# Re-timed slot table for the pipelined second stage, with a two-half `wrest` buffer between Vector and Pool

A Trainium2 kernel in raw Bass, reviewed for correctness before it was run.

## The reference

~~~python
import numpy as np
import jax
import jax.numpy as jnp
def _softmax(x, axis=-1):
    return jax.nn.softmax(x, axis=axis)
def _gelu(x):
    return jax.nn.gelu(x, approximate=True)
def _silu(x):
    return jax.nn.silu(x)
def _sigmoid(x):
    return jax.nn.sigmoid(x)
def _layernorm(x, axis=-1, eps=1e-5):
    m = jnp.mean(x, axis=axis, keepdims=True)
    v = jnp.var(x, axis=axis, keepdims=True)
    return (x - m) / jnp.sqrt(v + eps)
def _scatter_add(tgt, idx, src, axis=0):
    return tgt.at[idx].add(src)
def _segment_sum(src, seg, n):
    return jax.ops.segment_sum(src, seg, n)
kernel_name = 'mk_conv_preact_d2_conv_nchw256_cce28f'
def setup_inputs(seed: int = 0):
    np.random.seed(seed)
    _w = jnp.asarray
    def _rec_inputs():
        import jax
        import jax.numpy as jnp
        _gk = jax.random.key(seed)
        x = -0.0003929 + 0.9999 * jax.random.normal(jax.random.fold_in(_gk, 1), (4, 256, 128, 128), jnp.float32)
        return x
    x = _rec_inputs()
    def _L0_conv_setup():
        import jax, jax.numpy as jnp
        import numpy as np
        GROUP = 256
        K = 3
        EPS = 1e-05
        key = jax.random.key(seed)
        k1, k2 = jax.random.split(key, 2)
        n, c, h, w = (4, 256, 128, 128)
        Ck = c // GROUP
        oc = Ck * K * K
        x = jax.random.normal(k1, (n, c, h, w), jnp.float32)
        w_conv = jax.random.normal(k2, (oc, c), jnp.float32) * 0.02
        gamma = jnp.ones((oc,), jnp.float32)
        beta = jnp.zeros((oc,), jnp.float32)
        return {'x': x, 'w_conv': w_conv, 'gamma': gamma, 'beta': beta}
    _L0_conv_all = _L0_conv_setup()
    _L0_conv_in = {k: v for k, v in _L0_conv_all.items() if k in ('w_conv', 'gamma', 'beta', )}
    del _L0_conv_all
    def _L1_conv_setup():
        import jax, jax.numpy as jnp
        from jax import lax
        import numpy as np
        B_, C_, H_, W_ = (4, 256, 64, 64)
        DM = C_ // 4
        DI = 2 * DM
        NS = 16
        KC = 4
        RK = max(1, DM // 16)
        EPS = 1e-05
        def layernorm(x, g, b):
            m = jnp.mean(x, -1, keepdims=True)
            v = jnp.mean(jnp.square(x - m), -1, keepdims=True)
            return (x - m) * lax.rsqrt(v + EPS) * g + b
        def mamba(x, W_in, W_conv, b_conv, W_xproj, W_dt, b_dt, A_log, D_par, W_outp):
            Bt, L, _ = x.shape
            xz = x @ W_in.T
            xc, z = (xz[..., :DI], xz[..., DI:])
            xt = jnp.transpose(xc, (0, 2, 1))
            xt = lax.conv_general_dilated(xt, W_conv, (1,), [(KC - 1, 0)], feature_group_count=DI)
            xc = jax.nn.silu(jnp.transpose(xt + b_conv[None, :, None], (0, 2, 1)))
            x_dbl = xc @ W_xproj.T
            dt = jax.nn.softplus(x_dbl[..., :RK] @ W_dt.T + b_dt)
            Bm = x_dbl[..., RK:RK + NS]
            Cm = x_dbl[..., RK + NS:]
            A = -jnp.exp(A_log)
            a = jnp.exp(dt[..., None] * A)
            bx = dt[..., None] * Bm[:, :, None, :] * xc[..., None]
            def step(h, inp):
                a_t, b_t, c_t = inp
                h = a_t * h + b_t
                y = jnp.einsum('bdn,bn->bd', h, c_t)
                return (h, y)
            h0 = jnp.zeros((Bt, DI, NS), x.dtype)
            _, ys = lax.scan(step, h0, (jnp.swapaxes(a, 0, 1), jnp.swapaxes(bx, 0, 1), jnp.swapaxes(Cm, 0, 1)))
            y = jnp.swapaxes(ys, 0, 1) + xc * D_par
            y = y * jax.nn.silu(z)
            return y @ W_outp.T
        key = jax.random.key(seed)
        ks = jax.random.split(key, 16)
        r = lambda i, shape, s=0.02: jax.random.normal(ks[i], shape, jnp.float32) * s
        return dict(x=jax.random.normal(ks[0], (B_, C_, H_, W_), jnp.float32), g_norm=jnp.ones((C_,), jnp.float32), b_norm=jnp.zeros((C_,), jnp.float32), g_norm1=jnp.ones((DM,), jnp.float32), b_norm1=jnp.zeros((DM,), jnp.float32), W_in=r(1, (2 * DI, DM)), W_conv=r(2, (DI, 1, KC), 0.1), b_conv=r(3, (DI,)), W_xproj=r(4, (RK + 2 * NS, DI)), W_dt=r(5, (DI, RK), 0.1), b_dt=r(6, (DI,)), A_log=jnp.tile(jnp.log(jnp.arange(1, NS + 1, dtype=jnp.float32)), (DI, 1)), D_par=jnp.ones((DI,), jnp.float32), W_outp=r(7, (DM, DI)), skip_scale=jnp.ones((1,), jnp.float32), W_fc1=r(8, (4 * DM, DM)), b_fc1=jnp.zeros((4 * DM,), jnp.float32), W_fc2=r(9, (DM, 4 * DM)), b_fc2=jnp.zeros((DM,), jnp.float32), W_out=r(10, (C_, C_)), bn_g=jnp.ones((C_,), jnp.float32), bn_b=jnp.zeros((C_,), jnp.float32), bn_mean=jnp.zeros((C_,), jnp.float32), bn_var=jnp.ones((C_,), jnp.float32))
    _L1_conv_all = _L1_conv_setup()
    _L1_conv_in = {k: v for k, v in _L1_conv_all.items() if k in ('g_norm', 'b_norm', 'g_norm1', 'b_norm1', 'W_in', 'W_conv', 'b_conv', 'W_xproj', 'W_dt', 'b_dt', 'A_log', 'D_par', 'W_outp', 'skip_scale', 'W_fc1', 'b_fc1', 'W_fc2', 'b_fc2', 'W_out', 'bn_g', 'bn_b', 'bn_mean', 'bn_var', )}
    del _L1_conv_all
    return {
        "x": x,
        "L0_conv_w_conv": _L0_conv_in["w_conv"],
        "L0_conv_gamma": _L0_conv_in["gamma"],
        "L0_conv_beta": _L0_conv_in["beta"],
        "L1_conv_g_norm": _L1_conv_in["g_norm"],
        "L1_conv_b_norm": _L1_conv_in["b_norm"],
        "L1_conv_g_norm1": _L1_conv_in["g_norm1"],
        "L1_conv_b_norm1": _L1_conv_in["b_norm1"],
        "L1_conv_W_in": _L1_conv_in["W_in"],
        "L1_conv_W_conv": _L1_conv_in["W_conv"],
        "L1_conv_b_conv": _L1_conv_in["b_conv"],
        "L1_conv_W_xproj": _L1_conv_in["W_xproj"],
        "L1_conv_W_dt": _L1_conv_in["W_dt"],
        "L1_conv_b_dt": _L1_conv_in["b_dt"],
        "L1_conv_A_log": _L1_conv_in["A_log"],
        "L1_conv_D_par": _L1_conv_in["D_par"],
        "L1_conv_W_outp": _L1_conv_in["W_outp"],
        "L1_conv_skip_scale": _L1_conv_in["skip_scale"],
        "L1_conv_W_fc1": _L1_conv_in["W_fc1"],
        "L1_conv_b_fc1": _L1_conv_in["b_fc1"],
        "L1_conv_W_fc2": _L1_conv_in["W_fc2"],
        "L1_conv_b_fc2": _L1_conv_in["b_fc2"],
        "L1_conv_W_out": _L1_conv_in["W_out"],
        "L1_conv_bn_g": _L1_conv_in["bn_g"],
        "L1_conv_bn_b": _L1_conv_in["bn_b"],
        "L1_conv_bn_mean": _L1_conv_in["bn_mean"],
        "L1_conv_bn_var": _L1_conv_in["bn_var"],
    }
def reference(x, L0_conv_w_conv, L0_conv_gamma, L0_conv_beta, L1_conv_g_norm, L1_conv_b_norm, L1_conv_g_norm1, L1_conv_b_norm1, L1_conv_W_in, L1_conv_W_conv, L1_conv_b_conv, L1_conv_W_xproj, L1_conv_W_dt, L1_conv_b_dt, L1_conv_A_log, L1_conv_D_par, L1_conv_W_outp, L1_conv_skip_scale, L1_conv_W_fc1, L1_conv_b_fc1, L1_conv_W_fc2, L1_conv_b_fc2, L1_conv_W_out, L1_conv_bn_g, L1_conv_bn_b, L1_conv_bn_mean, L1_conv_bn_var):
    import jax
    import jax.numpy as jnp
    def _L0_conv_ref(x, w_conv, gamma, beta):
        import jax, jax.numpy as jnp
        import numpy as np
        GROUP = 256
        K = 3
        EPS = 1e-05
        n, c, h, w = x.shape
        Ck = c // GROUP
        kk = K * K
        xp = x.reshape(n, c, 16, h // 16, 16, w // 16).mean(axis=(3, 5))
        sigma = jnp.einsum('oc,nchw->nohw', w_conv, xp)
        mu = sigma.mean(axis=(0, 2, 3), keepdims=True)
        var = sigma.var(axis=(0, 2, 3), keepdims=True)
        sigma = (sigma - mu) * jax.lax.rsqrt(var + EPS) * gamma[None, :, None, None] + beta[None, :, None, None]
        xpad = jnp.pad(x, ((0, 0), (0, 0), (1, 1), (1, 1)))
        patches = jnp.stack([xpad[:, :, i:i + h, j:j + w] for i in range(K) for j in range(K)], axis=2)
        xg = patches.reshape(n, GROUP, Ck, kk, h * w)
        sg = sigma.reshape(n, Ck, kk, 16 * 16).transpose(0, 3, 1, 2)
        out = jnp.einsum('ngkps,ngkp->ngks', xg, sg)
        return out.reshape(n, c, h, w)
    def _L1_conv_ref(x, g_norm, b_norm, g_norm1, b_norm1, W_in, W_conv, b_conv, W_xproj, W_dt, b_dt, A_log, D_par, W_outp, skip_scale, W_fc1, b_fc1, W_fc2, b_fc2, W_out, bn_g, bn_b, bn_mean, bn_var):
        import jax, jax.numpy as jnp
        from jax import lax
        import numpy as np
        B_, C_, H_, W_ = (4, 256, 64, 64)
        DM = C_ // 4
        DI = 2 * DM
        NS = 16
        KC = 4
        RK = max(1, DM // 16)
        EPS = 1e-05
        def layernorm(x, g, b):
            m = jnp.mean(x, -1, keepdims=True)
            v = jnp.mean(jnp.square(x - m), -1, keepdims=True)
            return (x - m) * lax.rsqrt(v + EPS) * g + b
        def mamba(x, W_in, W_conv, b_conv, W_xproj, W_dt, b_dt, A_log, D_par, W_outp):
            Bt, L, _ = x.shape
            xz = x @ W_in.T
            xc, z = (xz[..., :DI], xz[..., DI:])
            xt = jnp.transpose(xc, (0, 2, 1))
            xt = lax.conv_general_dilated(xt, W_conv, (1,), [(KC - 1, 0)], feature_group_count=DI)
            xc = jax.nn.silu(jnp.transpose(xt + b_conv[None, :, None], (0, 2, 1)))
            x_dbl = xc @ W_xproj.T
            dt = jax.nn.softplus(x_dbl[..., :RK] @ W_dt.T + b_dt)
            Bm = x_dbl[..., RK:RK + NS]
            Cm = x_dbl[..., RK + NS:]
            A = -jnp.exp(A_log)
            a = jnp.exp(dt[..., None] * A)
            bx = dt[..., None] * Bm[:, :, None, :] * xc[..., None]
            def step(h, inp):
                a_t, b_t, c_t = inp
                h = a_t * h + b_t
                y = jnp.einsum('bdn,bn->bd', h, c_t)
                return (h, y)
            h0 = jnp.zeros((Bt, DI, NS), x.dtype)
            _, ys = lax.scan(step, h0, (jnp.swapaxes(a, 0, 1), jnp.swapaxes(bx, 0, 1), jnp.swapaxes(Cm, 0, 1)))
            y = jnp.swapaxes(ys, 0, 1) + xc * D_par
            y = y * jax.nn.silu(z)
            return y @ W_outp.T
        B, C, H, W = x.shape
        L = H * W
        x_flat = jnp.transpose(x.reshape(B, C, L), (0, 2, 1))
        x_norm = layernorm(x_flat, g_norm, b_norm)
        chunks = x_norm.reshape(B, L, 4, DM)
        xs = jnp.transpose(chunks, (2, 0, 1, 3)).reshape(4 * B, L, DM)
        ym = mamba(xs, W_in, W_conv, b_conv, W_xproj, W_dt, b_dt, A_log, D_par, W_outp)
        yn = layernorm(ym, g_norm1, b_norm1)
        yn = jax.nn.gelu(yn @ W_fc1.T + b_fc1, approximate=False) @ W_fc2.T + b_fc2
        ym = yn + skip_scale * xs
        ym = ym.reshape(4, B, L, DM)
        xi = jnp.transpose(ym, (1, 3, 0, 2)).reshape(B, C, H, W)
        y = jnp.einsum('bchw,oc->bohw', xi, W_out)
        scale = bn_g * lax.rsqrt(bn_var + EPS)
        y = y * scale[None, :, None, None] + (bn_b - bn_mean * scale)[None, :, None, None]
        return jax.nn.silu(y)
    def _gn(v, G=32, eps=1e-5):
        B_, C_, H_, W_ = v.shape
        g = v.reshape(B_, G, C_ // G, H_, W_)
        m = jnp.mean(g, axis=(2, 3, 4), keepdims=True)
        s = jnp.var(g, axis=(2, 3, 4), keepdims=True)
        return ((g - m) / jnp.sqrt(s + eps)).reshape(v.shape)
    def _ln_c(v, eps=1e-6):
        m = jnp.mean(v, axis=1, keepdims=True)
        s = jnp.var(v, axis=1, keepdims=True)
        return (v - m) / jnp.sqrt(s + eps)
    def _ln_t(v, eps=1e-5):
        m = jnp.mean(v, axis=-1, keepdims=True)
        s = jnp.var(v, axis=-1, keepdims=True)
        return (v - m) / jnp.sqrt(s + eps)
    def _to_tokens(v):
        B_, C_, H_, W_ = v.shape
        return v.reshape(B_, C_, H_ * W_).transpose(0, 2, 1)
    def _from_tokens(t, like):
        B_, C_, H_, W_ = like.shape
        return t.transpose(0, 2, 1).reshape(B_, C_, H_, W_)
    x = x + _L0_conv_ref(_gn(x), L0_conv_w_conv, L0_conv_gamma, L0_conv_beta)
    x = x + _L1_conv_ref(_gn(x), L1_conv_g_norm, L1_conv_b_norm, L1_conv_g_norm1, L1_conv_b_norm1, L1_conv_W_in, L1_conv_W_conv, L1_conv_b_conv, L1_conv_W_xproj, L1_conv_W_dt, L1_conv_b_dt, L1_conv_A_log, L1_conv_D_par, L1_conv_W_outp, L1_conv_skip_scale, L1_conv_W_fc1, L1_conv_b_fc1, L1_conv_W_fc2, L1_conv_b_fc2, L1_conv_W_out, L1_conv_bn_g, L1_conv_bn_b, L1_conv_bn_mean, L1_conv_bn_var)
    return x
_drawn_inputs = setup_inputs
def setup_inputs(seed=0):
    import zlib
    import numpy as np
    out = dict(_drawn_inputs(seed))
    spreads = {'L0_conv_gamma': (1.0, 0.2),
     'L0_conv_beta': (0.0, 0.1),
     'L1_conv_g_norm': (1.0, 0.6),
     'L1_conv_b_norm': (0.0, 0.8),
     'L1_conv_g_norm1': (1.0, 0.6),
     'L1_conv_b_norm1': (0.0, 0.8),
     'L1_conv_D_par': (1.0, 0.6),
     'L1_conv_b_fc1': (0.0, 0.8),
     'L1_conv_b_fc2': (0.0, 0.8),
     'L1_conv_bn_g': (1.0, 0.6),
     'L1_conv_bn_b': (0.0, 0.53),
     'L1_conv_bn_mean': (0.0, 0.456),
     'L1_conv_bn_var': (1.0, 0.6)}
    factors = {'L1_conv_W_in': 8.0,
     'L1_conv_W_conv': 8.0,
     'L1_conv_b_conv': 8.0,
     'L1_conv_W_xproj': 8.0,
     'L1_conv_W_dt': 8.0,
     'L1_conv_b_dt': 31.798,
     'L1_conv_A_log': 8.0,
     'L1_conv_W_outp': 8.0,
     'L1_conv_W_fc1': 8.0,
     'L1_conv_W_fc2': 8.0}
    for name, (base, spread) in spreads.items():
        noise = np.random.default_rng([zlib.crc32(name.encode()), seed]).standard_normal(out[name].shape)
        drawn = base * np.exp(spread * noise) if base else spread * noise
        out[name] = jnp.asarray(drawn.astype(out[name].dtype))
    for name, factor in factors.items():
        out[name] = (out[name] * factor).astype(out[name].dtype)
    return out
~~~

## The kernel before

This version passed the check below.

Parts that the change does not touch are left out, as marked.

~~~python
from contextlib import ExitStack
import concourse.bass as bass
from concourse import mybir
F32 = mybir.dt.float32
BF16 = mybir.dt.bfloat16
ALU = mybir.AluOpType
ACT = mybir.ActivationFunctionType
AX = mybir.AxisListType
NB, CH, HH, WW = 4, 256, 128, 128
HW = HH * WW
P = 128
NJ = CH // P
NI = NB * NJ
KK = 9
EPS = 1e-5
DM, DI, NS, KC, RK = 64, 128, 16, 4, 4
T = 512
NU = NB * HW // T
UPB = HW // T
NQ = 2 * NS
PX = 2048
NP = HW // PX
PR = PX // WW
PE_TAPS = (0, 1, 2, 3)
DVE_TAPS = (4, 5, 6, 7, 8)
RING = 4
EXP_LN = "natural_log_exp_and_others"
LEAD_B, LEAD_C, LEAD_EXP, LEAD_CC, LEAD_DRV, LAG = 2, -1, 4, -1, 1, 6
DEEP = 8
ADDED = (2, 6, 10, 14)
F_Z, F_ZC, F_CONV, F_SILU, F_DT, F_DTV, F_E, F_BC = 9, 10, 12, 17, 18, 19, 20, 20
F_W, F_LN, F_REST, F_HI, F_RES, F_MID, F_LO, F_DTU = 21, 22, 22, 21, 22, 23, 24, 24
B_OUTP, B_YMC, B_YSQ, B_YVAR, B_YRSTD, B_YN = 10, 11, 12, 13, 14, 15
B_FC1, B_FC1C, B_GELU, B_FC2, B_XI, B_XK = 24, 25, 29, 31, 32, 33
U_LOADX, U_WOUT, U_FIN, U_RES = 2, 33, 36, 38
U_HAT, U_MEAN, U_CEN, U_SQ, U_VAR, U_RSTD, U_XN, U_SHIFT = 34, 35, 36, 37, 38, 39, 40, 41
def split_slot(slot):
    return slot // (2 * NQ), slot % (2 * NQ)
def build(nc, x, w_conv, gamma, beta, g_norm, b_norm, g_norm1, b_norm1, W_inT, W_cv, b_conv, W_xp, W_xpT, W_dtT,
          b_dt, A_log, D_par, W_outpT, skip, W_fc1T, b_fc1, W_fc2T, b_fc2, W_outT, bn_g, bn_b, bn_m, bn_v, out):
    with ExitStack() as ctx:
        def sb(name, shape, dt=F32):
            return ctx.enter_context(nc.sbuf_tensor(name, shape, dt))
        def sem(name):
            return ctx.enter_context(nc.semaphore(name))
        PS = ctx.enter_context(nc.psum_tensor("PS", [P, 8, 512], F32))
        x1s = nc.dram_tensor("x1_scratch", (NU, P, NJ, T), F32, kind="Internal").ap()
        AW = 4096 + 3 * 8 * T + 6 * T
        XR0, XR1 = 18 * WW, 18 * 130
        arena = sb("arena", [P, AW])
        xa = [arena[:, i * PX:(i + 1) * PX] for i in range(4)]
        xb = [arena[:, i * XR0:(i + 1) * XR0].rearrange("p (r c) -> p r c", c=WW) for i in range(2)]
        o = 2 * XR0
        xh = [arena[:, o + i * XR1:o + (i + 1) * XR1].rearrange("p (r c) -> p r c", c=130) for i in range(2)]
        o += 2 * XR1
        x1t = [arena[:, o + i * PX:o + (i + 1) * PX] for i in range(2)]
        assert o + 2 * PX <= AW
        def ring(k):
            return arena[:, k * RING * T:(k + 1) * RING * T].rearrange("p (r t) -> p r t", t=T)
        drive, csb = [ring(k) for k in range(2)]
        o = 2 * RING * T
        decay, hst, prod = [arena[:, o + k * DEEP * T:o + (k + 1) * DEEP * T].rearrange("p (r t) -> p r t", t=T)
                            for k in range(3)]
        o += 3 * DEEP * T
        xres = arena[:, o:o + 2 * T]
        gel = [arena[:, o + 2 * T:o + 4 * T], arena[:, o + 4 * T:o + 6 * T]]
        assert o + 6 * T <= AW
        ident = sb("ident", [P, P])
        grp8 = sb("grp8", [P, P])
        ones = sb("ones", [P, P])
        mean256 = sb("mean256", [P, P])
        half64 = sb("half64", [P, P])
        sel = sb("sel", [3 * 2 * NS, 2 * NS, P], BF16)
        zrow = sb("zrow", [P, 130])
        wcT = sb("wcT", [P, NJ, KK])
        gam = sb("gam", [P, KK])
        bet = sb("bet", [P, KK])
        cvr = sb("cvr", [P, KC, P])
        wconv = sb("wconv", [P, 2, KC // 2, P])
        win = sb("win", [P, 2 * DI])
        wxp = sb("wxp", [RK, P])
        wdt = sb("wdt", [RK, P])
        wdx = sb("wdx", [P, P])
        wbc = sb("wbc", [P, 3 * 2 * NS])
        wop = sb("wop", [P, DM])
        wsum = sb("wsum", [P, 1])
        wfc1r = sb("wfc1r", [P, 4 * DM])
        wfc1 = sb("wfc1", [P, 4 * DM])
        wfc2 = sb("wfc2", [P, 2, DM])
        wout = sb("wout", [P, NJ, CH])
        cols = sb("cols", [P, 40])
        (c_bconv, c_bdt, c_D, c_skip, c_b2, c_g1, c_b1, c_eps, c_one) = [cols[:, i:i + 1] for i in range(9)]
        c_bfc1, c_gn, c_bn, c_bng, c_bnb, c_bnm, c_bnv = [cols[:, 10 + 2 * i:12 + 2 * i] for i in range(7)]
        c_scale, c_shift, c_tmp = [cols[:, 24 + 2 * i:26 + 2 * i] for i in range(3)]
        c_bf = cols[:, 30:32]
        aneg = sb("aneg", [P, NS])
        keep = sb("keep", [P, NU])
        keepc = sb("keepc", [P, 1])
        pooled = arena[:, 4 * PX:4 * PX + NI * 256].rearrange("p (i w) -> p i w", i=NI)
        bnst = sb("bnst", [P, 32, 6])
        mvt = sb("mvt", [P, 2])
        mv = sb("mv", [P, NI, 2])
        st = sb("st", [P, 8, NI])
        coef = sb("coef", [P, 2, NI])
        coefU = sb("coefU", [P, NU, 4])
        sg = sb("sg", [P, NI, KK])
        sgd = sb("sgd", [P, NI, KK])
        sq9 = sb("sq9", [P, NI, KK])
        s9 = sb("s9", [P, 4, KK])
        w9 = sb("w9", [P, NI * KK])
        dgw = sb("dgw", [P, 2, len(PE_TAPS), P])
        init = sb("init", [P, 4 * NS])
        xl = sb("xl", [P, 2 * T])
        xhat = sb("xhat", [P, NJ, T])
        fin = sb("fin", [P, NJ, T])
        rstd = sb("rstd", [P, T])
        xn = sb("xn", [P, NJ, 2, 3 + T])
        c_kb = sb("c_kb", [P, NJ])
        xk = sb("xk", [P, NJ, T])
        xi = sb("xi", [P, NJ, T])
        xc = sb("xc", [P, 2, 2 * T])
        sz = sb("sz", [P, 2, 2 * T])
        dt = sb("dt", [P, 2, 2 * T])
        du = sb("du", [P, 2, 2 * T])
        rlu = sb("rlu", [P, 2 * T])
        vab = sb("vab", [P, 2 * T])
        res3 = sb("res3", [DM, 2 * T])
        spl = sb("spl", [3 * 2 * NS, 2, 2 * T], BF16)
        ytmp = sb("ytmp", [P, T])
        yz = sb("yz", [P, 2, T])
        ymc = sb("ymc", [P, T])
        ysq = sb("ysq", [P, T])
        yrs = ysq
        yn = sb("yn", [P, T])
        wlog = sb("wlog", [P, 2 * T])
        sq = wlog[:, :].rearrange("p (j t) -> p j t", j=NJ)
        wrest = sb("wrest", [P, T])
        s_w = sem("weights_loaded")
        s_cst = sem("constants_made")
        s_za = sem("fill_done")
        s_aload = [sem(f"a_loaded{i}") for i in range(4)]
        s_aused = sem("a_used")
        s_dv = sem("dve_step")
        s_gp = sem("gn_to_pe")
        s_pg = sem("pe_to_gn")
        s_ga = sem("gn_to_act")
        s_ag = sem("act_to_gn")
        s_prep = sem("weights_ready")
        s_an = sem("a_negated")
        s_pp = sem("prep_from_pe")
        s_bload = [sem(f"b_loaded{i}") for i in range(2)]
        s_bused = sem("b_used")
        s_hat = sem("padded_ready")
        s_htap = sem("padded_used_dve")
        s_taps = sem("pe_taps_done")
        s_tapr = sem("pe_taps_read")
        s_diag = sem("diag_ready")
        s_x1 = sem("x1_ready")
        s_st = sem("x1_stored")
        s_x1free = sem("x1_buffer_free")
        u_free = sem("u_result_buffer_free")
        s_bst = sem("b_step")
        s_coef = sem("coefs_ready")
        s_c = sem("stage_c_start")
        s_mv = sem("statistics_kept")
        s_keep = sem("keep_copied")
        q_b, q_c, q_exp, q_cc = sem("q_B_ready"), sem("q_C_ready"), sem("q_decay_ready"), sem("q_C_copied")
        q_drv, q_scan, q_prod, q_sum = sem("q_drive_ready"), sem("q_scanned"), sem("q_product_ready"), sem("q_summed")
        k_y, k_yz = sem("k_y_read"), sem("k_yz_ready")
        u_xl, u_hat, u_mean, u_cen = sem("u_x_loaded"), sem("u_hat"), sem("u_mean"), sem("u_centred")
        u_sq, u_var, u_rstd, u_xg, u_xn = sem("u_sq"), sem("u_var"), sem("u_rstd"), sem("u_xg"), sem("u_xn")
        u_ln, u_hist = sem("u_lnvar"), sem("u_hist")
        q_add, u_shift, p_w, p_rest, p_dtin = (sem("q_added"), [sem(f"u_shifted{j}") for j in range(NJ)], sem("p_1_plus_e"), sem("p_log_rest"),
                                               sem("p_dt_first_part"))
        u_wout, u_fin, u_res, u_xr, u_out = (sem("u_wout"), sem("u_fin"), sem("u_res"), sem("u_xres_loaded"),
                                             sem("u_stored"))
        p_z, p_zc, p_conv, p_silu = sem("p_z"), sem("p_z_copied"), sem("p_conv"), sem("p_silu")
        p_rl = sem("p_dt_positive")
        p_dt, p_dtv, p_ln, p_e, p_dts, p_u = (sem("p_dt"), sem("p_dt_read"), sem("p_ln"), sem("p_e"), sem("p_dt_sum"),
                                              sem("p_u"))
        p_bc, p_h, p_r, p_m, p_l = sem("p_bc"), sem("p_hi"), sem("p_rest"), sem("p_mid"), sem("p_lo")
        p_op, p_ymc, p_ysq, p_yvar, p_yln, p_yrs, p_yn = [sem(f"p_{n}") for n in
                                                         ("outp", "ymc", "ysq", "yvar", "yln", "yrs", "yn")]
        p_f1, p_f1c, p_gel, p_f2, p_xi, p_xk = [sem(f"p_{n}") for n in
                                                       ("fc1", "fc1_copied", "gelu", "fc2", "xi", "xk")]
        xv = x.rearrange("b c h w -> (b c) (h w)")
        xrow = x.rearrange("b c h w -> (b c) h w")
        outv = out.rearrange("b (j p) h w -> b p j (h w)", p=P)
        NW = 27
        block = ctx.enter_context(nc.Block())
        def wait(eng, s, v):
            if isinstance(v, int) and v <= 0:
                return
# ... lines 194 to 256 left out
        def _(pool):
            fills = [(ident, 0.0), (grp8, 1 / 8), (ones, 1.0), (mean256, 1 / CH), (half64, 1 / DM), (sel, 0.0),
                     (zrow, 0.0), (keep, 1.0)]
            for tile, v in fills:
                pool.memset(tile[:], v).then_inc(s_za, 1)
            pool.wait_ge(s_za, len(fills))
            pool.affine_select(out=ident[:, :], in_=ident[:, :], compare_op=ALU.not_equal, fill=1.0, base=0,
                               pattern=[[-1, P]], channel_multiplier=1).then_inc(s_cst, 1)
            k = len(fills)
            for tile, g in ((grp8, 8), (half64, DM)):
                v = tile[:, :].rearrange("p (g e) -> p g e", e=g)
                pool.affine_select(out=v, in_=v, compare_op=ALU.is_ge, fill=0.0, base=0,
                                   pattern=[[-g, P // g], [0, g]], channel_multiplier=1).then_inc(s_za, 1)
                k += 1
                pool.wait_ge(s_za, k)
                pool.affine_select(out=v, in_=v, compare_op=ALU.is_ge, fill=0.0, base=g - 1,
                                   pattern=[[g, P // g], [0, g]], channel_multiplier=-1).then_inc(s_cst, 1)
            for r in range(3):
                pool.affine_select(out=sel[:, :, :], in_=sel[:, :, :], compare_op=ALU.not_equal, fill=1.0,
                                   base=-32 * r, pattern=[[-1, 2 * NS], [0, P]], channel_multiplier=1).then_inc(s_za, 1)
                k += 1
                pool.wait_ge(s_za, k)
            pool.memset(keep[:, UPB - 1:NU:UPB], 0.0).then_inc(s_cst, 1)
            with pool.Fori(0, NB) as b:
                for j in range(NJ):
                    for k in range(NP):
                        pool.wait_ge(s_x1, b * (NJ * NP) + (j * NP + k + 1))
                        pool.dma_start(x1s[bass.ds(b * UPB + k * (PX // T), PX // T), :, j, :].rearrange("u p t -> p u t"),
                                       x1t[k % 2].rearrange("p (u t) -> p u t", t=T)).then_inc(s_st, 16)
                        pool.wait_ge(s_st, b * (16 * NJ * NP) + 16 * (j * NP + k + 1))
                        pool.sem_inc(s_x1free, 1)
            pool.wait_ge(s_coef, 1)
            pool.sem_inc(s_c, 1)
            def keep_flag(u):
                wait(pool, q_prod, u * (2 * NQ))
                pool.sem_inc(s_keep, 1)
                pool.tensor_copy(keepc[:, :], keep[:, bass.ds(u, 1)]).then_inc(s_keep, 1)
                pool.wait_ge(s_keep, 2 * u + 2)
            def product(u, q):
                g = u * (2 * NQ) + q
                n, r = q % NS, q % DEEP
                pool.wait_ge(q_scan, g + 1)
                pool.tensor_tensor(init[:, q:q + 1], hst[:, r, T - 1:T], keepc[:, :], ALU.mult)
                pool.wait_ge(q_cc, g + 1)
                if not (isinstance(u, int) and u == 0 and q < DEEP):
                    pool.wait_ge(q_sum, g - (DEEP - 1))
                pool.tensor_tensor(prod[:, q % DEEP, :], hst[:, r, :], csb[:, q % RING, :], ALU.mult).then_inc(q_prod, 1)
                if n in ADDED:
                    pool.wait_ge(q_prod, g + 1)
                    pool.tensor_tensor(prod[:, q % DEEP, :], prod[:, q % DEEP, :], prod[:, (q - 1) % DEEP, :],
                                       ALU.add).then_inc(q_add, 1)
            def dt_first(u, j, c):
                k = (2 * u + j) * 2 + c + 1
                pool.wait_ge(p_rest, k)
                t = slice(c * T, (c + 1) * T)
                pool.tensor_tensor(rlu[:, t], rlu[:, t], wrest[:, :], ALU.subtract).then_inc(p_dtin, 1)
            def emit(u):
                if not (isinstance(u, int) and not 0 <= u < NU):
                    keep_flag(u)
                for q in range(2 * NQ):
                    if not (isinstance(u, int) and not 0 <= u < NU):
                        product(u, q)
                    for j in range(2):
                        for c in range(2):
                            run(u, q, dt_first, F_REST + c, j, c)
            front_steps.append(dt_first)
            emit(-1)
            emit(0)
            with pool.Fori(1, NU - 1) as u:
                emit(u)
            emit(NU - 1)
        @block.scalar
        def _(act):
            act.wait_ge(s_w, 16 * (NW + 14))
            act.activation(aneg[:, :], aneg[:, :], ACT.Exp).then_inc(s_an, 1)
            def gn_sqrt(n):
                act.wait_ge(s_ga, n)
                act.activation(st[:, 5, :], st[:, 4, :], ACT.Sqrt).then_inc(s_ag, 1)
            gn_sqrt(1)
            act.wait_ge(s_ga, 2)
            act.activation(s9[:, 2, :], s9[:, 1, :], ACT.Sqrt).then_inc(s_ag, 1)
            act.wait_ge(s_ga, 3)
            act.activation(c_tmp, c_scale, ACT.Sqrt).then_inc(s_ag, 1)
            act.wait_ge(s_ga, 4)
            with act.Fori(0, NB) as b:
                for j in range(NJ):
                    for k in range(NP):
                        n = b * (NJ * NP) + (j * NP + k)
                        lo, hi = (1 if k == 0 else 0), (17 if k == NP - 1 else 18)
                        act.wait_ge(s_bload[k % 2], b * (8 * NJ * NP) + 16 * ((j * NP + k) // 2 + 1))
                        act.wait_ge(s_htap, n + 1)
                        act.wait_ge(s_taps, n + 1)
                        if k == 0:
                            act.activation(xh[0][:, 0, :], zrow[:, :], ACT.Copy)
                        if k == NP - 1:
                            act.activation(xh[1][:, 17, :], zrow[:, :], ACT.Copy)
                        act.sem_inc(s_an, 1)
                        act.activation(xh[k % 2][:, lo:hi, 1:129], xb[k % 2][:, lo:hi, :], ACT.Identity,
                                       bias=coef[:, 1, bass.ds(b * NJ + j, 1)],
                                       scale=coef[:, 0, bass.ds(b * NJ + j, 1)]).then_inc(s_hat, 1)
            gn_sqrt(5)
            act.wait_ge(s_c, 1)
            act.preload_act_table_set(EXP_LN)
            def load_x(u):
                act.dma_start(xl[:, :].rearrange("p (a j t) -> p a j t", a=1, j=NJ),
                              x1s[bass.ds(u, 1)].rearrange("u p j t -> p u j t")).then_inc(u_xl, 16)
            def shift(u, j):
                act.wait_ge(u_xn, u * NJ + (j + 1))
                for c in range(2):
                    own, other = slice(c * DM, c * DM + DM), slice((1 - c) * DM, (1 - c) * DM + DM)
# ... lines 367 to 375 left out
            def silus(u, j):
                s = 2 * u + j
                wait(act, k_yz, 2 * s - 2)
                for c in range(2):
                    t = slice(c * T, (c + 1) * T)
# ... lines 381 to 386 left out
            def dt_exp(u, j, c):
                t, k = slice(c * T, (c + 1) * T), 2 * (2 * u + j) + c + 1
                act.wait_ge(p_dtv, k)
                act.activation(vab[:, t], vab[:, t], ACT.Exp, bias=c_bdt).then_inc(p_e, 1)
            def dt_log(u, j, c):
                t, k = slice(c * T, (c + 1) * T), 2 * (2 * u + j) + c + 1
                act.wait_ge(p_rest, k)
                act.activation(wlog[:, t], wlog[:, t], ACT.Ln).then_inc(p_ln, 1)
            def bc_hi(u, j, c):
                t, k = slice(c * T, (c + 1) * T), 2 * (2 * u + j) + c + 1
# ... lines 397 to 419 left out
            def skip_path(u, j):
                s = 2 * u + j
                act.wait_ge(u_xg, NJ * u + j + 1)
                wait(act, p_xi, s - 1)
                act.activation(xk[:, j, :], xhat[:, j, :], ACT.Identity, bias=c_kb[:, j:j + 1],
                               scale=c_skip).then_inc(p_xk, 1)
# ... lines 426 to 449 left out
            def emit(u):
                for slot in range(2 * NQ):
                    for step, lead in ((decays, LEAD_EXP), (copy_c, LEAD_CC)):
                        du, q = split_slot(slot + lead)
                        if exists(u + du):
                            step(u + du, q)
                    for step, at, du in ((load_x, U_LOADX, 1), (norm_sq, U_SQ, 1), (norm_rstd, U_RSTD, 1),
                                         (final, U_FIN, -1)):
                        if slot == at and exists(u + du):
                            step(u + du)
                    for j in range(2):
                        if slot == U_SHIFT + j and exists(u + 1):
                            shift(u + 1, j)
                        for c in range(2):
                            run(u, slot, dt_exp, F_E + c, j, c)
                            run(u, slot, dt_log, F_LN + c, j, c)
                            run(u, slot, bc_hi, F_HI + c, j, c)
                            run(u, slot, bc_mid, F_MID + c, j, c)
                        run(u, slot, silus, F_SILU, j)
                        run(u, slot, y_sq, B_YSQ, j)
                        run(u, slot, y_rstd, B_YRSTD, j)
                        run(u, slot, gelus, B_GELU, j)
                        if slot == j * NQ + B_XK - NQ:
                            if exists(u):
                                skip_path(u, j)
# ... lines 475 to 481 left out
        def _(pe):
# ... lines 483 to 531 left out
            W = [PS[:, 5, :], PS[:, 6, :]]
            V = PS[:, 7, :]
            def norm_mean(u):
                pe.wait_ge(u_hat, u + 1)
                wait(pe, p_xi, 2 * u - 2)
                pe.matmul(V, mean256[:, :], xhat[:, 0, :], start=True, stop=False)
                pe.matmul(V, mean256[:, :], xhat[:, 1, :], start=False, stop=True).then_inc(u_mean, 1)
# ... lines 539 to 542 left out
            def proj_z(u, j, c):
                pe.wait_ge(u_xn, NJ * u + j + 1)
                if c == 0 and j == 0:
                    wait(pe, u_fin, u - 1)
                elif c == 0:
                    wait(pe, p_gel, 2 * u - 1)
                pe.matmul(W[c], win[c * DM:(c + 1) * DM, DI:], xn[c * DM:(c + 1) * DM, j, c, 3:],
                          start=True, stop=True).then_inc(p_z, 1)
# ... lines 551 to 566 left out
            def out_proj(u, j):
                s = 2 * u + j
                pe.wait_ge(k_yz, 2 * s + 2)
                wait(pe, p_xi, s)
                if j == 0 and exists(u + 1) and not (isinstance(u, int) and u == NU - 1):
                    pe.wait_ge(u_ln, u + 2)
# ... lines 573 to 578 left out
            def fc1(u, j, i):
# ... lines 580 to 583 left out
                if i < 2:
# ... lines 585 to 588 left out
                    if j == 0:
                        wait(pe, u_fin, u)
                if i == 3:
                    pe.wait_ge(p_f1c, s + 1)
# ... lines 593 to 603 left out
            def w_out(u, h):
# ... lines 605 to 608 left out
                if h == 1:
                    ins.then_inc(u_wout, 1)
            def bcast(u, q, bank, row, count, copied):
                g = u * (2 * NQ) + q
                n, c, j = q % NS, q // NS % 2, q // NQ
# ... lines 614 to 617 left out
                pe.matmul(PS[:, bank + q % 2, :], sel[:, row + n, :], spl[:, j, c * T:(c + 1) * T],
                          start=True, stop=True).then_inc(count, 1)
            def total(u, q):
                n, c, j = q % NS, q // NS % 2, q // NQ
# ... lines 622 to 628 left out
                if n == 0:
                    wait(pe, k_y, chunk)
                pe.matmul(PS[:, 4, :], ident[:, :], prod[:, q % DEEP, :], start=(n == 0),
                          stop=(n == NS - 1), skip_group_check=True).then_inc(q_sum, 2 if n in ADDED else 1)
# ... lines 633 to 636 left out
            def emit(u):
                for slot in range(2 * NQ):
# ... lines 639 to 642 left out
                    if exists(u + du):
                        bcast(u + du, q, 2, NS, q_c, q_cc)
                    if slot == U_MEAN and exists(u + 1):
                        norm_mean(u + 1)
                    if slot == U_VAR and exists(u + 1):
                        norm_var(u + 1)
                    for h in range(2):
                        if slot == U_WOUT + h and exists(u - 1):
                            w_out(u - 1, h)
                    for j in range(2):
                        run(u, slot, out_proj, B_OUTP, j)
                        run(u, slot, y_var, B_YVAR, j)
                        for c in range(2):
                            run(u, slot, proj_z, F_Z + c, j, c)
                            for k in range(2):
                                run(u, slot, conv_k[k], F_CONV + 2 * c + k, j, c)
                            run(u, slot, proj_dt, F_DT + c, j, c)
                            run(u, slot, proj_bc, F_BC + c, j, c)
                        for i in range(4):
                            run(u, slot, fc1_i[i], B_FC1 + i, j)
                        run(u, slot, fc2, B_FC2, j)
                    du, q = split_slot(slot - LAG)
                    if exists(u + du):
# ... lines 666 to 673 left out
        def _(dve):
# ... lines 675 to 701 left out
            def gn_dve(n_gp, n_pg, n_ga):
# ... lines 703 to 705 left out
                link(dve.tensor_copy(st[:, 1, :], PS[:, 0, 0:NI]))
                link(dve.tensor_tensor(st[:, 2, :], st[:, 0, :], st[:, 1, :], ALU.subtract))
                link(dve.tensor_tensor(st[:, 2, :], st[:, 2, :], st[:, 2, :], ALU.mult))
                link(dve.tensor_tensor(st[:, 3, :], st[:, 2, :], mv[:, :, 1], ALU.add))
# ... lines 710 to 730 left out
            for i in range(NI):
                link(dve.tensor_tensor(sgd[:, i, :], sg[:, i, :], s9[:, 0, :], ALU.subtract))
            link(dve.tensor_tensor(sq9[:, :, :], sgd[:, :, :], sgd[:, :, :], ALU.mult))
            dve.sem_inc(s_gp, 1)
# ... lines 735 to 759 left out
            link(dve.tensor_scalar(wsum[:, :], wsum[:, :], 1 / DM, None, ALU.mult))
            link(dve.tensor_scalar(wop[:, :], wop[:, :], wsum[:, 0:1], None, ALU.subtract))
            link(dve.tensor_scalar(wfc1[:, :], wfc1r[:, :], c_g1, None, ALU.mult))
            dve.wait_ge(s_an, 1)
# ... lines 764 to 769 left out
            link(dve.tensor_tensor(c_tmp, c_scale, c_bnm, ALU.mult))
            link(dve.tensor_tensor(c_shift, c_bnb, c_tmp, ALU.subtract))
            dve.sem_inc(s_prep, 1)
            dve.wait_ge(s_cst, 4)
# ... lines 774 to 824 left out
                                         coef[:, i:i + 1, b * NJ:(b + 1) * NJ].to_broadcast([P, UPB, NJ])))
            dve.sem_inc(s_coef, 1)
            dve.wait_ge(s_c, 1)
            dve.sem_inc(u_res, 1)
            dve.sem_inc(u_free, 1)
            def norm_hat(u):
                dve.wait_ge(u_xl, (u + 1) * 16)
                wait(dve, p_xk, 2 * u)
                for j in range(NJ):
                    ins = dve.tensor_scalar(xhat[:, j, :], xl[:, j * T:(j + 1) * T],
                                            coefU[:, bass.ds(u, 1), j:j + 1].rearrange("p a k -> p (a k)"),
                                            coefU[:, bass.ds(u, 1), 2 + j:3 + j].rearrange("p a k -> p (a k)"),
                                            ALU.mult, ALU.add)
                ins.then_inc(u_hat, 1)
            def norm_centre(u):
                dve.wait_ge(u_mean, u + 1)
                for j in range(NJ):
                    ins = dve.tensor_tensor(xhat[:, j, :], xhat[:, j, :], PS[:, 7, :], ALU.subtract)
                ins.then_inc(u_cen, 1)
            def norm_out(u, j):
                own = [xn[c * DM:(c + 1) * DM, j, c, :] for c in range(2)]
                if not (isinstance(u, int) and u == 0):
                    dve.wait_ge(u_shift[j], 32 * u)
                    dve.sem_inc(u_hist, 1)
                    for c in range(2):
                        ins = dve.tensor_scalar(own[c][:, 0:3], own[c][:, T:T + 3],
                                                keep[c * DM:(c + 1) * DM, bass.ds(u - 1, 1)], None, ALU.mult)
                    ins.then_inc(u_hist, 1)
                    dve.wait_ge(u_hist, 2 * (NJ * (u - 1) + j + 1))
                dve.wait_ge(u_rstd, u + 1)
                dve.scalar_tensor_tensor(out=xhat[:, j, :], in0=xhat[:, j, :], scalar=c_gn[:, j:j + 1],
                                         in1=rstd[:, :], op0=ALU.mult, op1=ALU.mult).then_inc(u_xg, 1)
                dve.wait_ge(u_xg, NJ * u + j + 1)
                for c in range(2):
                    ins = dve.tensor_scalar(own[c][:, 3:], xhat[c * DM:(c + 1) * DM, j, :],
                                            c_bn[c * DM:(c + 1) * DM, j:j + 1], None, ALU.add)
                ins.then_inc(u_xn, 1)
            def count(u, j, c):
                return 2 * (2 * u + j) + c + 1
            def z_copy(u, j, c):
                dve.wait_ge(p_z, count(u, j, c))
                dve.tensor_copy(sz[:, j, c * T:(c + 1) * T], PS[:, 5 + c, :]).then_inc(p_zc, 1)
            def dt_read(u, j, c):
                t = slice(c * T, (c + 1) * T)
                dve.wait_ge(p_dt, count(u, j, c))
                dve.tensor_scalar(rlu[:, t], PS[:, 5 + c, :], c_bdt, 0.0, ALU.add, ALU.max).then_inc(p_rl, 1)
                dve.wait_ge(p_rl, count(u, j, c))
                dve.scalar_tensor_tensor(out=vab[:, t], in0=rlu[:, t], scalar=-2.0, in1=PS[:, 5 + c, :],
                                         op0=ALU.mult, op1=ALU.add).then_inc(p_dtv, 1)
            def dt_rest(u, j, c):
                t = slice(c * T, (c + 1) * T)
                dve.wait_ge(p_e, count(u, j, c))
                dve.tensor_scalar(wlog[:, t], vab[:, t], 1.0, None, ALU.add).then_inc(p_w, 1)
                dve.wait_ge(p_w, count(u, j, c))
                wait(dve, p_dtin, count(u, j, c) - 1)
                dve.scalar_tensor_tensor(out=wrest[:, :], in0=wlog[:, t], scalar=-1.0, in1=vab[:, t],
                                         op0=ALU.add, op1=ALU.subtract).then_inc(p_rest, 1)
            def dt_sum(u, j, c):
                t = slice(c * T, (c + 1) * T)
                dve.wait_ge(p_ln, count(u, j, c))
                dve.wait_ge(p_dtin, count(u, j, c))
                dve.tensor_tensor(dt[:, j, t], wlog[:, t], rlu[:, t], ALU.add).then_inc(p_dts, 1)
                dve.wait_ge(p_dts, count(u, j, c))
                dve.tensor_tensor(du[:, j, t], dt[:, j, t], xc[:, j, t], ALU.mult).then_inc(p_u, 1)
            def bc_rest(u, j, c):
                t = slice(c * T, (c + 1) * T)
                dve.wait_ge(p_h, count(u, j, c))
                dve.tensor_tensor(res3[:, t], PS[0:64, 5 + c, :], spl[0:64, j, t], ALU.subtract).then_inc(p_r, 1)
            def bc_low(u, j, c):
                t = slice(c * T, (c + 1) * T)
                dve.wait_ge(p_m, count(u, j, c))
                dve.tensor_tensor(spl[0:32, j, t], res3[0:32, t], spl[0:32, j, t], ALU.subtract).then_inc(p_l, 1)
            def y_copy(u, j):
                dve.wait_ge(p_op, 2 * u + j + 1)
                dve.tensor_copy(ymc[:, :], PS[:, 7, :]).then_inc(p_ymc, 1)
            def y_norm(u, j):
                dve.wait_ge(p_yrs, 2 * u + j + 1)
                dve.tensor_tensor(yn[:, :], ymc[:, :], yrs[:, :], ALU.mult).then_inc(p_yn, 1)
            def fc1_copy(u, j):
                dve.wait_ge(p_f1, 4 * (2 * u + j) + 1)
                dve.tensor_copy(gel[0][:, 0:T], PS[:, 5, :]).then_inc(p_f1c, 1)
            def mix_in(u, j):
                s = 2 * u + j
                dve.wait_ge(p_f2, s + 1)
                dve.wait_ge(p_xk, s + 1)
                dve.tensor_tensor(xi[:, j, :], PS[:, 7, :], xk[:, j, :], ALU.add).then_inc(p_xi, 1)
            def result(u):
                dve.wait_ge(u_fin, u + 1)
                dve.wait_ge(u_xr, (u + 1) * 16)
                fo = fin[:, :, :].rearrange("p j t -> p (j t)")
                dve.tensor_tensor(fo, xres, fo, ALU.add).then_inc(u_res, 1)
            def drive_q(u, q):
                c, j = q // NS % 2, q // NQ
                dve.wait_ge(q_b, u * (2 * NQ) + q + 1)
                dve.tensor_tensor(drive[:, q % RING, :], du[:, j, c * T:(c + 1) * T], PS[:, q % 2, :],
                                  ALU.mult).then_inc(q_drv, 1)
            def scan_q(u, q):
                g = u * (2 * NQ) + q
                dve.wait_ge(q_drv, g + 1)
                dve.wait_ge(q_exp, g + 1)
                if not (isinstance(u, int) and u == 0 and q < DEEP):
                    dve.wait_ge(q_prod, g - (DEEP - 1))
                dve.tensor_tensor_scan(hst[:, q % DEEP, :], decay[:, q % DEEP, :], drive[:, q % RING, :],
                                       init[:, q:q + 1], ALU.mult, ALU.add).then_inc(q_scan, 1)
            def y_end(u, j, c):
                s = 2 * u + j
                dve.wait_ge(q_sum, s * NQ + (c + 1) * NS)
                dve.scalar_tensor_tensor(out=ytmp[:, :], in0=xc[:, j, c * T:(c + 1) * T], scalar=c_D,
                                         in1=PS[:, 4, :], op0=ALU.mult, op1=ALU.add).then_inc(k_y, 1)
                dve.wait_ge(k_y, s * 2 + (c + 1))
                wait(dve, p_op, s)
                dve.tensor_tensor(yz[:, c, :], ytmp[:, :], sz[:, j, c * T:(c + 1) * T], ALU.mult).then_inc(k_yz, 1)
            front_steps.extend([z_copy, dt_read, dt_rest, dt_sum, bc_rest, bc_low])
            def emit(u):
                for slot in range(2 * NQ):
# ... lines 940 to 944 left out
                    for c in range(4):
                        du_, q = split_slot(NS * (c + 1) + LAG)
                        if slot == q and exists(u - du_):
                            y_end(u - du_, c // 2, c % 2)
                    if slot == U_HAT and exists(u + 1):
                        norm_hat(u + 1)
                    if slot == U_CEN and exists(u + 1):
                        norm_centre(u + 1)
                    for j in range(NJ):
                        if slot == U_XN + j and exists(u + 1):
                            norm_out(u + 1, j)
                    if slot == U_RES and exists(u - 1):
                        result(u - 1)
                    for j in range(2):
                        run(u, slot, y_copy, B_YMC, j)
                        run(u, slot, y_norm, B_YN, j)
                        run(u, slot, fc1_copy, B_FC1C, j)
                        run(u, slot, mix_in, B_XI, j)
                        for c in range(2):
                            run(u, slot, z_copy, F_ZC + c, j, c)
                            run(u, slot, dt_read, F_DTV + c, j, c)
                            run(u, slot, dt_rest, F_W + c, j, c)
                            run(u, slot, bc_rest, F_RES + c, j, c)
                            run(u, slot, bc_low, F_LO + c, j, c)
                            run(u, slot, dt_sum, F_DTU + c, j, c)
            emit(-1)
            emit(0)
# ... lines 972 to 975 left out
def kernel(**inputs):
# ... lines 977 to 993 left out
    for name, a in arranged:
        a = _np.ascontiguousarray(a)
        arrays[f"in_{name}"] = a
        args.append(nc.dram_tensor(f"in_{name}", a.shape, _mybir.dt.from_np(a.dtype), kind="ExternalInput").ap())
    args.append(nc.dram_tensor("out_y", (NB, CH, HH, WW), _mybir.dt.float32, kind="ExternalOutput").ap())
# ... lines 999 to 1002 left out
~~~

## The change

Most of the slot constants that place the steps of the second stage in the 64-slot unit are moved by one or two slots, so that producers finish before their consumers' turn and engines wait less on each other. The softplus remainder `wrest` grows to two halves, one per chunk `c`. Vector can then write the second chunk's remainder without waiting for Pool to consume the first. The wait on `p_dtin` is loosened by one to match.

~~~diff
--- before.py
+++ after.py
@@ -27,14 +27,14 @@
 EXP_LN = "natural_log_exp_and_others"
 LEAD_B, LEAD_C, LEAD_EXP, LEAD_CC, LEAD_DRV, LAG = 2, -1, 4, -1, 1, 6
 DEEP = 8
 ADDED = (2, 6, 10, 14)
-F_Z, F_ZC, F_CONV, F_SILU, F_DT, F_DTV, F_E, F_BC = 9, 10, 12, 17, 18, 19, 20, 20
-F_W, F_LN, F_REST, F_HI, F_RES, F_MID, F_LO, F_DTU = 21, 22, 22, 21, 22, 23, 24, 24
+F_Z, F_ZC, F_CONV, F_SILU, F_DT, F_DTV, F_E, F_BC = 11, 12, 13, 17, 20, 21, 22, 22
+F_W, F_LN, F_REST, F_HI, F_RES, F_MID, F_LO, F_DTU = 23, 24, 22, 23, 24, 25, 26, 26
 B_OUTP, B_YMC, B_YSQ, B_YVAR, B_YRSTD, B_YN = 10, 11, 12, 13, 14, 15
-B_FC1, B_FC1C, B_GELU, B_FC2, B_XI, B_XK = 24, 25, 29, 31, 32, 33
-U_LOADX, U_WOUT, U_FIN, U_RES = 2, 33, 36, 38
-U_HAT, U_MEAN, U_CEN, U_SQ, U_VAR, U_RSTD, U_XN, U_SHIFT = 34, 35, 36, 37, 38, 39, 40, 41
+B_FC1, B_FC1C, B_GELU, B_FC2, B_XI, B_XK = 25, 26, 29, 32, 33, 34
+U_LOADX, U_WOUT, U_FIN, U_RES = 3, 34, 37, 39
+U_HAT, U_MEAN, U_CEN, U_SQ, U_VAR, U_RSTD, U_XN, U_SHIFT = 35, 36, 37, 38, 39, 40, 41, 42
 def split_slot(slot):
     return slot // (2 * NQ), slot % (2 * NQ)
 def build(nc, x, w_conv, gamma, beta, g_norm, b_norm, g_norm1, b_norm1, W_inT, W_cv, b_conv, W_xp, W_xpT, W_dtT,
           b_dt, A_log, D_par, W_outpT, skip, W_fc1T, b_fc1, W_fc2T, b_fc2, W_outT, bn_g, bn_b, bn_m, bn_v, out):
@@ -133,9 +133,9 @@
         yrs = ysq
         yn = sb("yn", [P, T])
         wlog = sb("wlog", [P, 2 * T])
         sq = wlog[:, :].rearrange("p (j t) -> p j t", j=NJ)
-        wrest = sb("wrest", [P, T])
+        wrest = sb("wrest", [P, 2 * T])
         s_w = sem("weights_loaded")
         s_cst = sem("constants_made")
         s_za = sem("fill_done")
         s_aload = [sem(f"a_loaded{i}") for i in range(4)]
@@ -308,9 +308,9 @@
             def dt_first(u, j, c):
                 k = (2 * u + j) * 2 + c + 1
                 pool.wait_ge(p_rest, k)
                 t = slice(c * T, (c + 1) * T)
-                pool.tensor_tensor(rlu[:, t], rlu[:, t], wrest[:, :], ALU.subtract).then_inc(p_dtin, 1)
+                pool.tensor_tensor(rlu[:, t], rlu[:, t], wrest[:, t], ALU.subtract).then_inc(p_dtin, 1)
             def emit(u):
                 if not (isinstance(u, int) and not 0 <= u < NU):
                     keep_flag(u)
                 for q in range(2 * NQ):
@@ -875,10 +875,10 @@
                 t = slice(c * T, (c + 1) * T)
                 dve.wait_ge(p_e, count(u, j, c))
                 dve.tensor_scalar(wlog[:, t], vab[:, t], 1.0, None, ALU.add).then_inc(p_w, 1)
                 dve.wait_ge(p_w, count(u, j, c))
-                wait(dve, p_dtin, count(u, j, c) - 1)
-                dve.scalar_tensor_tensor(out=wrest[:, :], in0=wlog[:, t], scalar=-1.0, in1=vab[:, t],
+                wait(dve, p_dtin, count(u, j, c) - 2)
+                dve.scalar_tensor_tensor(out=wrest[:, t], in0=wlog[:, t], scalar=-1.0, in1=vab[:, t],
                                          op0=ALU.add, op1=ALU.subtract).then_inc(p_rest, 1)
             def dt_sum(u, j, c):
                 t = slice(c * T, (c + 1) * T)
                 dve.wait_ge(p_ln, count(u, j, c))
~~~

## The check

The check is the build for the chip, then a run in the instruction-level simulator with its race detector on. The run must end, and the outputs must be finite and agree with the reference within bounds. The ways it can end:

A. it passes
B. a data race: two accesses to the same memory (SBUF, PSUM or DRAM) that nothing orders, a PSUM bank conflict among them
C. a semaphore race: a wait that different increments can meet, or an increment or clear that is not ordered with a wait and can change what the wait sees
D. deadlock or hang: instructions wait on each other for ever, whether the build finds the cycle, the simulator stops, or the run times out
E. NaN or inf turns up in an output or on the way
F. wrong values: finite, but they differ from the reference by more than the check allows
G. a read of memory that was never written or still holds another tile's data, or an access out of bounds
H. the build refuses the kernel: no space, an operand or instruction that the hardware rules do not allow, or a check of the builder such as low-precision accumulation
I. the chip stops the program with an error

## The review, before the run

**`wrest` (least trusted place).** Vector writes `wrest[:, t]` in `dt_rest` and Pool reads it in `dt_first` after `wait_ge(p_rest, k)`. Reuse of a half is guarded by `wait(dve, p_dtin, count(u, j, c) - 2)`. With s = 2u+j and c=0, count is 2s+1 and the wait is 2s-1, which is exactly the previous reader of half 0. With c=1 the wait is 2s, the previous reader of half 1. The first two calls give -1 and 0, which `wait` skips. `dt_sum` of the previous half has also already waited for its full `p_dtin` count, so `rlu` is covered before the next `dt_read`.

**`F_REST` stays 22 while `F_W` becomes 23.** Pool now reaches `dt_first` for c=0 after product 22, one slot before Vector's `dt_rest`. A cycle needs Vector slot 23 to depend on a later Pool step.
- Scan 23 waits `q_prod` ≥ 16, which is product 15.
- Drive 24 needs the B broadcast from PE slot 22. Total 16 on PE needs product 16.
- `y_end` at slot 22 needs total 15.
- `dt_exp` sits in ACT slot 22. If the hidden `copy_c` guards its 4-deep ring in the usual way, copy 21 needs product 17.

The c=1 case at Pool slot 23 against Vector 24 shifts the scan, drive, `dt_exp` and `copy_c` numbers by one. The `DEEP = 8` and `RING = 4` rings absorb the lag. `emit(-1)` on Pool has no products, only the two `dt_first` steps of unit 0.

**Front chain.** The order is DT 20, DTV 21, E 22, W 23, LN 24, DTU 26, then BC 22, HI 23, RES 24, MID 25, LO 26. Each consumer is at least a slot after its producer, with the old gaps. Deadlines hold: decay for q=32 runs in ACT slot 28 and its `dt_sum` in Vector slot 26. The B broadcast for q=32 runs in PE slot 30, after `bc_low` at 26.

**Banks 5 and 6.** PE order is z 11–12, conv 13–16, dt 20–21, bc 22–23, fc1 25–28, w_out 34–35, next z 43. This is the old relative order. `z_copy` 12 precedes conv 13. `bc_rest` 24/25 precedes fc1 i=0/1 at 25/26. In Vector slot 26 `fc1_copy` now comes ahead of `bc_low`, so a hidden fc1 wait on `p_l` would cycle. The last PSUM reader is `bc_rest`, so `p_r` is the natural wait, but that line is not shown.

**Bank 7.** Order is fc2 32, mean 36, var 39, out_proj 42, y_var 45, fc1 i=2 at 59, next fc2 at 64. `out_proj` now precedes `proj_z`, but it carries its own waits on `p_xi` and `u_ln`. `fc2` for j=0 moves to slot 0 of the next unit. `run` already had to carry `mix_in` across that boundary with `B_XI` 32.

**Unit-level steps.**
- `skip_path` 2/34 follows `mix_in` 1/33. `norm_hat` 35 waits `p_xk` from ACT 34.
- `load_x` has no wait of its own, but at slot 3 it still follows `skip_path` at slot 2, which waits `u_xg`.
- `sq` aliases `wlog`: `dt_sum` ends at slot 27, `norm_sq` is at 38, PE reads at 39, and the next `dt_rest` is at 55. `u_cen` and `u_rstd` order these.
- `y_end` at 22 now falls between `dt_read` and `dt_rest`. It needs PE slot 21 only, and `proj_bc` c=1 at PE 23 waits on Vector 22, so there is no cycle.

**Space.** Adding every `sb` call gives about 209,100 bytes per partition before and 211,150 after, plus a few hundred for alignment. The Trainium skill's SBUF page gives roughly 208 KiB usable, or 212,992 bytes. It fits with about 1.5 KiB left.

**Numerics, shapes and initialisation.** The arithmetic is unchanged. Both halves of `wrest` are written before they are read, and the slices match `rlu` in width.

The remaining doubt is in hidden waits and the thin space margin.

Chances: A 86%, B 4%, C 1%, D 5%, E 0.5%, F 1%, G 0.5%, H 1.5%, I 0.5%.

Forecast: A

## The result

The version passed the check.

## Which parts matter

Each of these was run through the same check:

- the change without its part at lines 31 to 36 (from `F_Z, F_ZC, F_CONV, F_SILU, F_DT, F_DTV, F_E, F_BC = 9, 10, 12, 17, 18,`) of the kernel before: passed the check
- the change without its part at lines 312 to 312 (from `pool.tensor_tensor(rlu[:, t], rlu[:, t], wrest[:, :], ALU.subtract).th`) of the kernel before: was refused by the build ("AssertionError: tensor_tensor free size mismatch: AP[0] has 512 elements per partition, AP[2] has 1024 elements per partition /   line 323, in _: emit(-1) /   line 321, in emit: run(u, q, dt_first, F_REST + c, j, c)")
- the change without its part at lines 879 to 880 (from `wait(dve, p_dtin, count(u, j, c) - 1)`) of the kernel before: was refused by the build ("AssertionError: scalar_tensor_tensor free size mismatch: AP[0] has 1024 elements per partition, AP[1] has 512 elements per partition /   line 970, in _: emit(-1) /   line 966, in emit: run(u, slot, dt_rest, F_W + c, j, c)")

## Why

**`wrest` across Vector and Pool.** Vector writes a half in `dt_rest` and increments `p_rest`. Pool reads that half in `dt_first` after `pool.wait_ge(p_rest, k)`, where k is the same count. Reuse is guarded by `wait(dve, p_dtin, count(u, j, c) - 2)`. With s = 2u+j, half 0 waits for 2s−1 and half 1 for 2s. Those are the counts of the last Pool read of the same half.

`dt_sum` backs this up. It waits for its own full `p_dtin` count, and the slot numbers place it ahead of the next j's `dt_rest` on Vector.

The loosened wait is safe only because there are two halves. With one half, the c=1 write at Vector slot 24 would need Pool's read number 2s+1 but would wait only for 2s. The `dt_sum` that waits for 2s+1 comes later, at slot 26, so that write would race with Pool's read (not run).

The two refused runs show that the widened buffer needs both slices changed with it. Leaving Pool's old `wrest[:, :]` in place gave the build's "tensor_tensor free size mismatch". Leaving out the Vector part gave the matching `scalar_tensor_tensor` refusal. Both slips stop at the build, so neither run tests the race.

**`wlog`.** `dt_log` overwrites it in place, but only after `p_rest`, when Vector has read it. Its alias `sq` is written at ACT slot 38 and read by PE at slot 39. The `dt_sum` calls of the one group end at slot 27, and the next `dt_rest` is at slot 55. `norm_out` waits for `u_rstd` at slots 41 and 42, before that `dt_rest`. The bodies of `norm_sq` and `norm_var` are left out.

**`F_REST` at 22 against `F_W` at 23.** In slot order Pool's `dt_first` now stands one slot before the `dt_rest` it waits for.
- Pool is the waiter. It has finished product 22.
- Vector is the holder. To reach `dt_rest` it needs scan 23, hence product 15, and drive 24, whose broadcast leaves PE at slot 22 beside total 16.
- All of these lie behind product 22, and the run ended without a hang.

Pool is also not really early. Product 22 waits on `q_cc`, and with `LEAD_CC` at −1 that copy stands in ACT slot 23. A `F_REST` far enough ahead of `F_W` to hold back a product that Vector's scans need would deadlock (not run).

**Bank 7 and the unit steps.** `mix_in` is at slots 1 and 33, `skip_path` at 2 and 34, `norm_hat` at 35 and `norm_mean` at 36. The visible waits match: `wait(act, p_xi, s - 1)`, `wait(dve, p_xk, 2 * u)` and `wait(pe, p_xi, 2 * u - 2)`. Each producer stands one slot or more ahead of its consumer. These waits, not the slot numbers, give the order. A step that carries such a wait, moved ahead of its producer, costs time or closes a cycle.

**`xl`.** `load_x` has no wait, but ACT has earlier passed the wait on `u_xn` in `shift`. Vector increments that after `norm_hat` has read `xl`.

**Space.** The shown `sb` calls sum to about 211,150 bytes per partition, against roughly 212,990 usable. Another 2 KiB buffer would exceed that estimate (not run).

**Not settled.** The change without the slot table also passed, so both tables pass the check with the two-half buffer. No run paired the new table with the old single-half buffer. The new table was not split further, so its single moves are untested one by one. Several waits are left out, among them some of `fc1`'s and those of `proj_dt` and `copy_c`. The pass shows no fault in them, but not their margin. No run shows whether the version is faster.

## On a chip

The pass does not show that the new slot positions save time on a chip: the Trainium skill's SBUF page says a Vector instruction with two SBUF inputs contends with a GpSimd instruction that reads SBUF. `dt_rest` and `dt_first` are such a pair, and they can now overlap on different halves. The effect of that overlap is not shown.

## The review in hindsight

The forecast was right. The deciding step was working the guard out with numbers: "With s = 2u+j and c=0, count is 2s+1 and the wait is 2s-1, which is exactly the previous reader of half 0." The second was listing what Vector slot 23 needs from Pool and finding nothing later than product 22.

Two points can be added. The review says Pool "now reaches `dt_first` for c=0 after product 22, one slot before Vector's `dt_rest`". Product 22 already waits on the `q_cc` that ACT's slot 23 is placed to raise, so the lead is nominal. For `load_x`, the review relied on `skip_path` at slot 2, whose wait on `u_xg` is sound; `shift` on ACT had already waited on `u_xn` in the previous unit. Neither changes the verdict. The doubt over `fc1_copy` ahead of `bc_low` was rightly left open, since that wait is not shown.

## What to carry to other kernels

When a wait is loosened because a buffer has been split, work out for each half which earlier read the new count covers, and check that the width, the writer's slice and the reader's slice all changed together. Here the build refused the two half-made versions that were run. When steps move in a slot table, list what the holder needs from the waiter before it reaches the awaited step. Any of it that lies beyond the point where the waiter stands closes a cycle. Check separately the steps that have no wait of their own, such as `load_x`, since a move can break an order that program order alone gave.
